# A change to a kernel

A Trainium2 kernel in Tile for eight cores. Each change is traced through the code before it is run; then its result is given, and at the end why.

## The inputs

From the reference program:

~~~python
kernel_name = 'mk_xattn_seq_d1_seqx_r8_24beea'
~~~

The reference program's inputs, by name, type and shape, before any split over the cores:

~~~text
x: bfloat16 [4, 256, 160]
ctx_2048: bfloat16 [4, 1601, 256]
fside_S_0: bfloat16 [256]
L0_xattn_W_q: bfloat16 [160, 160]
L0_xattn_W_k: bfloat16 [256, 160]
L0_xattn_W_v: bfloat16 [256, 160]
L0_xattn_W_k_ip: bfloat16 [256, 160]
L0_xattn_W_v_ip: bfloat16 [256, 160]
L0_xattn_W_out: bfloat16 [160, 160]
L0_xattn_b_out: bfloat16 [160]
~~~

## The kernel

This version passes the check below. Lines that stand in the diff are not repeated here, as marked.

~~~python
import numpy as np
import concourse.bass as bass
import concourse.tile as tile
from concourse import mybir
BF = mybir.dt.bfloat16
F32 = mybir.dt.float32
AF = mybir.ActivationFunctionType
OP = mybir.AluOpType
AX = mybir.AxisListType
NG, NJ = 5, 3
W = 280
UW = 269
SCALE = 8.0 ** -0.5
LN_SCALE = float(2.0 ** 20)
def input_shard_spec():
    b = ("core_a", "core_b")
    return {"x": (b, "hbm", None), "ctx_2048": (b, None, None), "fside_S_0": ("hbm",)}
def kernel(tc, ins, outs):
    nc = tc.nc
    out = outs[0]
    x, ctx, fs = ins["x"], ins["ctx_2048"], ins["fside_S_0"]
# ... lines 22 to 36 stand in the diff
        maskt = sb.tile([128, 4], F32, name="maskt")
        xt = sb.tile([128, 160], BF, name="xt")
        WQ = sb.tile([80, 2, 160], BF, name="WQ")
        WK = sb.tile([128, 2, 160], BF, name="WK")
        WVI = sb.tile([128, 2, 164], BF, name="WVI")
        WKI = sb.tile([128, 2, 160], BF, name="WKI")
        WVP = sb.tile([128, 2, 160], BF, name="WVP")
        WW = sb.tile([48, 5, 160], BF, name="WW")
# ... lines 45 to 87 stand in the diff
                    for r in range(4):
                        nc.tensor.matmul(q_ps[32 * r:32 * r + 32, g - lo, :], WQ[:, a, 32 * g:32 * g + 32], xT[:, a, :],
                                         start=(a == 0), stop=(a == 1), tile_position=(0, 32 * r), skip_group_check=True)
# ... lines 91 to 97 stand in the diff
        def transposes(s, tps, engs):
            for eh in range(2):
                for c in range(4):
                    nc.tensor.transpose(tps[eh][:, c, :], EC[0][:, 4 * s + c, 8:264].rearrange("p (e a) -> p a e", a=2)[:, eh, :], eye[:])
                engs[eh](ETs[s][:, eh], tps[eh])
        vcopy, acopy = nc.vector.tensor_copy, nc.scalar.copy
        def kproj(s, gs, kp, copy):
            for i, g in enumerate(gs):
                for eh in range(2):
                    for r in range(4):
                        nc.tensor.matmul(kp[32 * r:32 * r + 32, i, :], WK[:, eh, 32 * g:32 * g + 32],
                                         ETs[s][:, eh, r, :], start=(eh == 0), stop=(eh == 1),
                                         tile_position=(0, 32 * r), skip_group_check=True)
            copy(KG[gs[0]][:, s, :], kp[:, 0, :])
# ... lines 112 to 193 stand in the diff
                for eh in range(2):
                    for r in range(4):
# ... lines 196 to 232 stand in the diff
        ipn = sb.tile([128, 4], F32, name="ipn")
        lnb = sb.tile([128, 1], F32, name="lnb")
        nc.gpsimd.memset(lnb[:], float(0.5 * np.log(LN_SCALE)))
        lnh = sb.tile([128, 1], F32, name="lnh")
        nc.gpsimd.memset(lnh[:], float(0.5 * np.log(LN_SCALE) + np.log(0.5)))
        ones = sb.tile([128, 128], BF, name="ones")
        nc.gpsimd.memset(ones[:], 1.0)
        sq = sb.tile([128, 2, 4], BF, name="sq")
        nc.gpsimd.tensor_tensor(sq[:], ETT[:, :, 61:65], ETT[:, :, 61:65], OP.mult)
        def ip_setup():
            b = bank([128, 512], F32, "ips")
            ki = b[0:32, 0:40].rearrange("p (w g n) -> p w g n", w=2, g=5)
            for w, t in ((0, WKI), (1, WVP)):
                for g in range(NG):
                    for eh in range(2):
                        nc.tensor.matmul(ki[:, w, g, :], t[:, eh, 32 * g:32 * g + 32], ETT[:, eh, 61:65],
                                         start=(eh == 0), stop=(eh == 1), skip_group_check=True)
            for eh in range(2):
                nc.tensor.matmul(b[:, 48:52], ones[:], sq[:, eh, :], start=(eh == 0), stop=(eh == 1),
                                 skip_group_check=True)
            for j in range(4):
                nc.vector.tensor_scalar(KB[:, :, :, j, :], ki, maskt[0:32, j:j + 1], None, OP.mult)
            nc.vector.tensor_scalar(ipn[:], b[:, 48:52], 1e-24, None, OP.max)
            nc.scalar.activation(ipn[:], ipn[:], AF.Ln, scale=LN_SCALE)
            nc.scalar.activation(ipn[:], ipn[:], AF.Exp, scale=-0.5, bias=lnb[:])
            sip = b[:, 64:144]
            for g in range(NG):
# ... lines 260 to 331 stand in the diff
                nsq, rz, rz2, f, nm, zi = (st[:, i:i + 1] for i in range(6))
                nc.scalar.activation(junk[:], ub[:, e0:e0 + 256], AF.Square, accum_out=nsq)
                nc.vector.reciprocal(rz, ub[:, zc:zc + 1])
                nc.vector.tensor_scalar(Y[:, g, 8 * j:8 * j + 8], ub[:, vc:vc + 8], rz, None, OP.mult)
                nc.vector.tensor_tensor(rz2, rz, rz, OP.mult)
                nc.vector.tensor_scalar(f, nsq, rz2, 1e-24, OP.mult, OP.max)
                nc.scalar.activation(f, f, AF.Ln, scale=LN_SCALE)
                nc.scalar.activation(f, f, AF.Exp, scale=-0.5, bias=lnh[:])
                nc.vector.tensor_tensor(f, f, rz, OP.mult)
                fu = wk_pool.tile([128, 4], F32, name="ful", tag="ful", bufs=4)
                nc.vector.tensor_tensor(fu[:], ub[:, zc + 1:zc + 5], ipn[:], OP.mult)
                nc.vector.scalar_tensor_tensor(fu[:], fu[:], f, SIP[:, g, j, :], OP.mult, OP.add)
                nc.vector.tensor_reduce(nm, fu[:], AX.X, OP.max, negate=True)
# ... lines 345 to 390 stand in the diff
        nc.tensor.matmul(o_ps, yT[:, NG - 1, :], WW[:, NG - 1, :], start=False, stop=True)
        mine = sb.tile([128, 160], BF, name="mine")
        nc.vector.tensor_tensor(mine[:], o_ps, xb[:], OP.add)
        every = sb.tile([128, 8, 160], BF, name="every")
        with tc.collective(replica_groups=[list(range(8))], shared_outs=[every[:]], sems=1) as cc:
            (recv,) = cc.sems
            cc.remote_dma_broadcast_einops(every[:], mine[:], remote_sem=recv, repeat="R p f -> S p R f")
            cc.wait_inc(recv, 16, acquire=[every[:]])
        nc.sync.dma_start(out=out[:, :, :].rearrange("b (h p) o -> p (b h) o", p=128), in_=every[:])
~~~

## The check

Each version is built for the chip and then run in the instruction-level simulator with its race detector on. The run must end, and the outputs must be finite and agree with the reference within bounds. A version can fail by a data race, a semaphore race, a deadlock, NaN or inf, wrong values, a read of memory that it has not written, or a refusal by the build. The simulator fills memory that was never written with NaN and refuses most reads of bytes that still belong to an earlier tile. Tile gives a tile its slot at its first write; tiles of one tag take their slots in the order in which the code first writes them, while other ready work may be reordered; a deadlock over slots is found when the kernel is built.

## Change 1, to the kernel above

~~~diff
--- before.py
+++ after.py
@@ -22,15 +22,13 @@
     wq, wk, wv = ins["L0_xattn_W_q"], ins["L0_xattn_W_k"], ins["L0_xattn_W_v"]
     wki, wvi = ins["L0_xattn_W_k_ip"], ins["L0_xattn_W_v_ip"]
     wo, bo = ins["L0_xattn_W_out"], ins["L0_xattn_b_out"]
-    cc_ = (np.arange(128) % 32) // 8
-    mask_d = nc.inline_tensor((cc_[:, None] == np.arange(4)[None, :]).astype(np.float32), name="c_mask")
     from contextlib import ExitStack
     with ExitStack() as es:
         sb = es.enter_context(tc.tile_pool(name="sb", bufs=1))
         wk_pool = es.enter_context(tc.tile_pool(name="wkp", bufs=2))
         ps = es.enter_context(tc.tile_pool(name="ps", bufs=1, space=bass.MemoryType.PSUM))
-        def bank(shape, dt=F32, name="bk"):
-            return ps.tile(shape, dt, name=name, tag="u", bufs=4)
+        def bank(shape, dt=F32, name="bk", tag="ub"):
+            return ps.tile(shape, dt, name=name, tag=tag, bufs=2)
         EC = [sb.tile([128, 12, W], BF, name=f"EC{c}") for c in range(4)]
         main = ctx[0, 0:1536, :].rearrange("(p c) e -> p c e", c=12)
         eye = sb.tile([128, 128], BF, name="eye")
@@ -45,43 +43,46 @@
         fsb = sb.tile([128, 1], BF, name="fsb")
         bob = sb.tile([128, 160], BF, name="bob")
         tl = sb.tile([65, 256], BF, name="tl")
-        ET5 = sb.tile([128, 2, 5, W], BF, name="ET5")
+        ET5 = sb.tile([128, 10, W], BF, name="ET5")
         nc.scalar.preload_act_table_set("natural_log_exp_and_others")
         warm = sb.tile([128, 512], BF, name="warm")
         nc.vector.memset(warm[:], 0.0)
         nc.gpsimd.memset(eye[:], 1.0)
         nc.gpsimd.affine_select(eye[:], eye[:], [[-1, 128]], OP.is_equal, 0.0, base=0, channel_multiplier=1)
-        nc.sync.dma_start(out=xt[:], in_=x[0, :, :])
+        m16 = sb.tile([128, 4, 4], F32, name="m16")
+        nc.gpsimd.memset(m16[:], 1.0)
+        nc.gpsimd.affine_select(m16[:], m16[:], [[-8, 4], [-32, 4]], OP.is_ge, 0.0, base=0, channel_multiplier=1)
+        nc.gpsimd.affine_select(m16[:], m16[:], [[8, 4], [32, 4]], OP.is_ge, 0.0, base=7, channel_multiplier=-1)
+        nc.vector.tensor_reduce(maskt[:], m16[:], AX.X, OP.add)
+        nc.sync.dma_start(out=EC[0][:, 0:4, 8:264], in_=main[:, 0:4, :])
+        nc.scalar.dma_start(out=xt[:], in_=x[0, :, :])
+        nc.gpsimd.dma_start(out=tl[:], in_=ctx[0, 1536:1601, :])
         nc.sync.dma_start(out=WQ[:], in_=wq[:, :].rearrange("(p a) c -> p a c", a=2))
-        nc.sync.dma_start(out=EC[0][:, 0:4, 8:264], in_=main[:, 0:4, :])
-        nc.scalar.dma_start(out=maskt[:], in_=mask_d[:, :])
-        nc.sync.dma_start(out=WK[:], in_=wk[:, :].rearrange("(p a) c -> p a c", a=2))
+        nc.scalar.dma_start(out=WK[:], in_=wk[:, :].rearrange("(p a) c -> p a c", a=2))
         nc.sync.dma_start(out=EC[0][:, 4:8, 8:264], in_=main[:, 4:8, :])
-        nc.scalar.dma_start(out=tl[:], in_=ctx[0, 1536:1601, :])
         nc.scalar.dma_start(out=WVI[:, :, 0:160], in_=wv[:, :].rearrange("(p a) c -> p a c", a=2))
         nc.sync.dma_start(out=EC[0][:, 8:12, 8:264], in_=main[:, 8:12, :])
         nc.sync.dma_start(out=EC[1][:, :, 8:264], in_=main[:, :, :])
-        for j in range(4):
-            for hf in range(2):
-                nc.sync.dma_start(out=ET5[32 * j:32 * j + 32, hf, :, 8:264],
-                                  in_=ctx[0, 1536 + 32 * hf:1568 + 32 * hf, :].unsqueeze(1).to_broadcast([32, 5, 256]))
-        nc.gpsimd.dma_start(out=WKI[:], in_=wki[:, :].rearrange("(p a) c -> p a c", a=2))
-        nc.gpsimd.dma_start(out=WVP[:], in_=wvi[:, :].rearrange("(p a) c -> p a c", a=2))
-        nc.gpsimd.dma_start(out=WW[0:32, :, :], in_=wo[:, :].rearrange("(g p) o -> p g o", p=32))
-        nc.gpsimd.dma_start(out=fsb[:], in_=fs[:].rearrange("(p a) -> p a", a=1))
-        nc.gpsimd.dma_start(out=bob[:], in_=bo[:].partition_broadcast(128))
+        for k in range(2):
+            nc.sync.dma_start(out=ET5[64 * k:64 * k + 64, :, 8:264],
+                              in_=ctx[0, 1536:1600, :].unsqueeze(1).to_broadcast([64, 10, 256]))
+        nc.sync.dma_start(out=WKI[:], in_=wki[:, :].rearrange("(p a) c -> p a c", a=2))
+        nc.sync.dma_start(out=WVP[:], in_=wvi[:, :].rearrange("(p a) c -> p a c", a=2))
         nc.sync.dma_start(out=EC[2][:, :, 8:264], in_=main[:, :, :])
         nc.sync.dma_start(out=EC[3][:, :, 8:264], in_=main[:, :, :])
+        nc.sync.dma_start(out=WW[0:32, :, :], in_=wo[:, :].rearrange("(g p) o -> p g o", p=32))
+        nc.sync.dma_start(out=fsb[:], in_=fs[:].rearrange("(p a) -> p a", a=1))
+        nc.sync.dma_start(out=bob[:], in_=bo[:].partition_broadcast(128))
         for c in range(4):
             nc.gpsimd.memset(EC[c][:, :, 264:265], 1.0)
-        nc.gpsimd.memset(ET5[:, :, :, 264:265], 1.0)
-        wps = bank([128, 512], F32, "wps")
-        for _ in range(4):
-            nc.tensor.matmul(wps[:], warm[:, 0:128], warm[:], start=True, stop=True)
-        xT_ps = bank([80, 2, 128], BF, "xT_ps")
+        nc.gpsimd.memset(ET5[:, :, 264:265], 1.0)
+        wps = bank([128, 512], F32, "wps", "ua")
+        def warmup(k, n):
+            for _ in range(k):
+                nc.tensor.matmul(wps[:, 0:n], warm[:, 0:128], warm[:, 0:n], start=True, stop=True)
         xT = sb.tile([80, 2, 128], BF, name="xT")
         QR = sb.tile([128, 5, 128], BF, name="QR")
-        QB = sb.tile([128, 5, 4, 128], BF, name="QB")
+        QB = [sb.tile([128, 4, 128], BF, name=f"QB_{g}") for g in range(NG)]
         def qgroups(lo, hi, q_ps):
             for g in range(lo, hi):
                 for a in range(2):
@@ -91,7 +92,7 @@
             nc.vector.tensor_copy(QR[:, lo:hi, :], q_ps)
         def qmask(g):
             for j in range(4):
-                nc.vector.tensor_scalar(QB[:, g, j, :], QR[:, g, :], maskt[:, j:j + 1], None, OP.mult)
+                nc.vector.tensor_scalar(QB[g][:, j, :], QR[:, g, :], maskt[:, j:j + 1], None, OP.mult)
         ETs = [sb.tile([128, 2, 4, 128], BF, name=f"ET_{s}") for s in range(NJ)]
         KG = [sb.tile([128, NJ, 128], BF, name=f"KG_{g}") for g in range(NG)]
         VT = sb.tile([128, 12, 164], BF, name="VT")
@@ -112,82 +113,48 @@
         def slots(e, c0, c1):
             ap = EC[e][:, c0:c1, :]
             return bass.AP(tensor=ap.tensor, offset=ap.offset, ap=[ap.ap[0], [W, c1 - c0], [UW, 2], [1, 8]])
-        def vproj(c0, copy):
-            vp = bank([128, 3, 164], F32, "vp")
-            for i in range(3):
+        def vproj(c0, tag):
+            vp = bank([128, 2, 164], F32, "vp", tag)
+            for i in range(2):
                 c = c0 + i
                 for eh in range(2):
                     nc.tensor.matmul(vp[:, i, :], ETs[c // 4][:, eh, c % 4, :], WVI[:, eh, :],
                                      start=(eh == 0), stop=(eh == 1))
-            copy(VT[:, c0:c0 + 3, :], vp[:])
-        def fill_v(g, c0=0, c1=12):
-            for pr in range(2):
-                h = 4 * g + 2 * pr
-                nc.gpsimd.tensor_copy(slots(2 * (g % 2) + pr, c0, c1),
-                                      VT[:, c0:c1, 8 * h:8 * h + 16].rearrange("p c (k d) -> p c k d", k=2))
-        def fill_ip(cs, c0=0, c1=12):
-            for c in cs:
-                nc.gpsimd.tensor_copy(EC[c][:, c0:c1, 265:269], VT[:, c0:c1, 160:164])
+            vcopy(VT[:, c0:c0 + 2, :], vp[:])
+        def fill_v(g, pr, c0=0, c1=12):
+            h = 4 * g + 2 * pr
+            nc.gpsimd.tensor_copy(slots(2 * (g % 2) + pr, c0, c1),
+                                  VT[:, c0:c1, 8 * h:8 * h + 16].rearrange("p c (k d) -> p c k d", k=2))
+        def fill_ip(c, c0=0, c1=12):
+            nc.gpsimd.tensor_copy(EC[c][:, c0:c1, 265:269], VT[:, c0:c1, 160:164])
         PT = {}
         def scores(g, s):
             sc = ps.tile([128, 4, 512], F32, name="sc", tag="sc", bufs=1)
             for r in range(4):
                 nc.tensor.matmul(sc[:, r, :], KG[g][32 * r:32 * r + 32, s, :],
-                                 QB[32 * r:32 * r + 32, g].rearrange("p h s -> p (h s)"),
+                                 QB[g][32 * r:32 * r + 32].rearrange("p h s -> p (h s)"),
                                  start=True, stop=True, tile_position=(32 * r, 0))
-            pt = wk_pool.tile([128, 4, 4, 128], BF, name="pt", tag="pt", bufs=5)
+            pt = wk_pool.tile([128, 4, 4, 128], BF, name="pt", tag="pt", bufs=7)
             nc.scalar.activation(pt[:].rearrange("p r h s -> p r (h s)"), sc[:], AF.Exp, scale=SCALE)
             PT[g, s] = pt
         UB = {}
-        def umain(g, s):
-            if s == 0:
-                UB[g] = [bank([128, 512], F32, f"ub{j}") for j in range(4)]
-            for j in range(4):
+        PTT = {}
+        def umain(g, s, heads, stop=False):
+            for j in heads:
+                if s == 0:
+                    UB[g, j] = bank([128, 512], F32, f"ub{j}", "ua" if j < 2 else "ub")
                 e = EC[2 * (g % 2) + j // 2]
                 o = 0 if j % 2 == 0 else 8
                 for c in range(4):
-                    nc.tensor.matmul(UB[g][j][:, 0:UW], PT[g, s][:, c, j, :], e[:, 4 * s + c, o:o + UW],
-                                     start=(s == 0 and c == 0), stop=(s == NJ - 1 and c == 3))
-        def utail(g):
-            for half in range(2):
-                n = 32 if half == 0 else 29
-                for j in range(4):
-                    o = 0 if j % 2 == 0 else 8
-                    nc.tensor.matmul(UB[g][j][:, 0:UW], PTT["t"][32 * j:32 * j + n, half, g, :],
-                                     ET5[32 * j:32 * j + n, half, g, o:o + UW],
-                                     start=False, stop=False, tile_position=(32 * j, 0))
-        def half(n):
-            return bank([128, 4, 128], BF, n)
-        for a in range(2):
-            nc.tensor.transpose(xT_ps[:, a, :], xt[:].rearrange("p (c a) -> p a c", a=2)[:, a, :], eye[:])
-        vcopy(xT[:], xT_ps[:])
-        tp0 = [half("tp0")[:], half("tp0")[:]]
-        qgroups(0, 1, bank([128, 1, 128], F32, "q0")[:])
-        qmask(0)
-        transposes(0, tp0, (vcopy, acopy))
-        kproj(0, [0], bank([128, 1, 128], F32, "kp")[:], vcopy)
-        scores(0, 0)
-        transposes(1, [half("tp1")[:], half("tp1")[:]], (vcopy, acopy))
-        tt = bank([128, 2, 66], BF, "tt")
-        for eh in range(2):
-            nc.tensor.transpose(tt[:, eh, 0:65], tl[:].rearrange("p (e a) -> p a e", a=2)[:, eh, :], eye[0:65, 0:65])
-        ETT = sb.tile([128, 2, 65], BF, name="ETT")
-        nc.vector.tensor_copy(ETT[:], tt[:, :, 0:65])
-        nc.gpsimd.tensor_copy(WVI[:, :, 160:164], ETT[:, :, 61:65])
-        kproj(1, [0], bank([128, 1, 128], F32, "kp")[:], vcopy)
-        scores(0, 1)
-        transposes(2, [half("tp2")[:], half("tp2")[:]], (vcopy, acopy))
-        for c0 in (0, 3):
-            vproj(c0, vcopy)
-            fill_v(0, c0, c0 + 3)
-            fill_ip([0, 1], c0, c0 + 3)
-        kproj(2, [0], bank([128, 1, 128], F32, "kp")[:], vcopy)
-        scores(0, 2)
-        qgroups(1, 5, bank([128, 4, 128], F32, "q_ps")[:])
-        for c0 in (6, 9):
-            vproj(c0, vcopy)
-            fill_v(0, c0, c0 + 3)
-            fill_ip([0, 1], c0, c0 + 3)
+                    nc.tensor.matmul(UB[g, j][:, 0:UW], PT[g, s][:, c, j, :], e[:, 4 * s + c, o:o + UW],
+                                     start=(s == 0 and c == 0), stop=(stop and c == 3))
+        def utail(g, heads, stop=False):
+            for j in heads:
+                o = 0 if j % 2 == 0 else 8
+                k = 64 * (j % 2)
+                u = 2 * g + j // 2
+                nc.tensor.matmul(UB[g, j][:, 0:UW], PTT["t"][k:k + 61, u // 4, u % 4, :], ET5[k:k + 61, u, o:o + UW],
+                                 start=False, stop=stop, tile_position=(k, 0))
         def prep(g):
             kp = bank([128, NJ, 128], F32, "kp3")
             for s in range(NJ):
@@ -196,37 +163,75 @@
                         nc.tensor.matmul(kp[32 * r:32 * r + 32, s, :], WK[:, eh, 32 * g:32 * g + 32],
                                          ETs[s][:, eh, r, :], start=(eh == 0), stop=(eh == 1),
                                          tile_position=(0, 32 * r), skip_group_check=True)
-            nc.vector.tensor_copy(KG[g][:], kp[:])
+            vcopy(KG[g][:], kp[:])
             qmask(g)
-        KTB = sb.tile([64, 5, 4, 32], BF, name="KTB")
-        KTS = sb.tile([64, 5, 32], BF, name="KTS")
-        VTT = sb.tile([128, 2, 164], BF, name="VTT")
-        mis = bank([128, 512], F32, "mis")
-        kt_ps = mis[0:64, 328:488].rearrange("p (g t) -> p g t", g=5)
-        vt_ps = mis[:, 0:328].rearrange("p (h c) -> p h c", h=2)
+        warmup(5, 512)
+        xT_ps = bank([80, 2, 128], BF, "xT_ps", "ua")
+        tp0 = [bank([128, 4, 128], BF, "tp0")[:] for _ in range(2)]
+        transposes(0, tp0, (vcopy, acopy))
+        for a in range(2):
+            nc.tensor.transpose(xT_ps[:, a, :], xt[:].rearrange("p (c a) -> p a c", a=2)[:, a, :], eye[:])
+        vcopy(xT[:], xT_ps[:])
+        qgroups(0, 1, bank([128, 1, 128], F32, "q0", "ua")[:])
+        kproj(0, [0], bank([128, 1, 128], F32, "kp", "ua")[:], acopy)
+        qmask(0)
+        scores(0, 0)
+        tt = bank([128, 2, 66], BF, "tt", "ua")
+        for eh in range(2):
+            nc.tensor.transpose(tt[:, eh, 0:65], tl[:].rearrange("p (e a) -> p a e", a=2)[:, eh, :], eye[0:65, 0:65])
+        ETT = sb.tile([128, 2, 65], BF, name="ETT")
+        vcopy(ETT[:], tt[:, :, 0:65])
+        vcopy(WVI[:, :, 160:164], ETT[:, :, 61:65])
+        tp1 = bank([128, 2, 4, 128], BF, "tp1")
+        transposes(1, [tp1[:, 0], tp1[:, 1]], (vcopy, vcopy))
+        kproj(1, [0], bank([128, 1, 128], F32, "kp", "ub")[:], vcopy)
+        for c0 in (0, 2):
+            vproj(c0, "ua")
+            fill_v(0, 0, c0, c0 + 2)
+            fill_ip(0, c0, c0 + 2)
+        scores(0, 1)
+        tp2 = bank([128, 2, 4, 128], BF, "tp2")
+        transposes(2, [tp2[:, 0], tp2[:, 1]], (vcopy, vcopy))
+        kproj(2, [0], bank([128, 1, 128], F32, "kp", "ub")[:], vcopy)
+        scores(0, 2)
+        umain(0, 0, (0, 1))
+        for c0 in (4, 6):
+            vproj(c0, "ub")
+            fill_v(0, 0, c0, c0 + 2)
+            fill_ip(0, c0, c0 + 2)
+        umain(0, 1, (0, 1))
+        for c0 in (8, 10):
+            vproj(c0, "ub")
+            fill_v(0, 0, c0, c0 + 2)
+            fill_ip(0, c0, c0 + 2)
+        qgroups(1, 5, bank([128, 4, 128], F32, "q_ps")[:])
+        KTS = sb.tile([128, 5, 64], BF, name="KTS")
+        KTB = sb.tile([128, 5, 4, 64], BF, name="KTB")
+        VTT = sb.tile([128, 160], BF, name="VTT")
+        kt_ps = bank([128, 5, 64], F32, "kt_ps")
         for g in range(NG):
             for eh in range(2):
-                for r in range(2):
+                for r in range(4):
                     nc.tensor.matmul(kt_ps[32 * r:32 * r + 32, g, :], WK[:, eh, 32 * g:32 * g + 32],
-                                     ETT[:, eh, 32 * r:32 * r + 32], start=(eh == 0), stop=(eh == 1),
+                                     ETT[:, eh, 0:64], start=(eh == 0), stop=(eh == 1),
                                      tile_position=(0, 32 * r), skip_group_check=True)
-        for hf in range(2):
-            for eh in range(2):
-                for r in range(4):
-                    nc.tensor.matmul(vt_ps[32 * r:32 * r + 32, hf, :], ETT[:, eh, 32 * hf:32 * hf + 32],
-                                     WVI[:, eh, :], start=(eh == 0), stop=(eh == 1),
-                                     tile_position=(0, 32 * r), skip_group_check=True)
-        nc.vector.tensor_copy(KTS[:], kt_ps)
-        nc.vector.tensor_copy(VTT[:], vt_ps)
+        vcopy(KTS[:], kt_ps[:])
         for j in range(4):
-            nc.vector.tensor_scalar(KTB[:, :, j, :], KTS[:], maskt[0:64, j:j + 1], None, OP.mult)
-        nc.gpsimd.tensor_copy(ET5[:, :, :, 265:269], VTT[:, :, 160:164].unsqueeze(2).to_broadcast([128, 2, 5, 4]))
-        for j in range(4):
-            o = 0 if j % 2 == 0 else 269
-            nc.gpsimd.tensor_copy(
-                ET5[32 * j:32 * j + 32, :, :, o:o + 8],
-                VTT[32 * j:32 * j + 32, :, 0:160].rearrange("p h (g q) -> p h g q", g=5)[:, :, :, 8 * j:8 * j + 8])
+            nc.vector.tensor_scalar(KTB[:, :, j, :], KTS[:], maskt[:, j:j + 1], None, OP.mult)
+        fill_v(0, 1)
+        fill_ip(1)
+        umain(0, 2, (0, 1))
         prep(1)
+        vt_ps = bank([128, 164], F32, "vt_ps")
+        for eh in range(2):
+            for k in range(2):
+                nc.tensor.matmul(vt_ps[64 * k:64 * k + 64, :], ETT[:, eh, 0:64], WVI[:, eh, :],
+                                 start=(eh == 0), stop=(eh == 1), tile_position=(0, 64 * k), skip_group_check=True)
+        vcopy(VTT[:], vt_ps[:, 0:160])
+        vcopy(ET5[:, :, 265:269], vt_ps[:, 160:164].unsqueeze(1).to_broadcast([128, 10, 4]))
+        for k in range(2):
+            nc.gpsimd.tensor_copy(ET5[64 * k:64 * k + 64, :, 269 * k:269 * k + 8],
+                                  VTT[64 * k:64 * k + 64, :].rearrange("p (u d) -> p u d", u=10)[:, :, 8 * k:8 * k + 8])
         KB = sb.tile([32, 2, 5, 4, 4], BF, name="KB")
         SIP = sb.tile([128, 5, 4, 4], F32, name="SIP")
         Y = sb.tile([128, 5, 48], BF, name="Y")
@@ -260,72 +265,74 @@
                 nc.tensor.matmul(sip[:, 16 * g:16 * g + 16], QR[0:32, g, :], KB[:, 0, g].rearrange("p j n -> p (j n)"),
                                  start=True, stop=True, skip_group_check=True)
             nc.vector.tensor_scalar(SIP[:].rearrange("p g j n -> p (g j n)"), sip, SCALE, None, OP.mult)
-        PTT = {}
         def tails():
             sc = ps.tile([128, 4, 512], F32, name="sc", tag="sc", bufs=1)
-            for g in range(NG):
-                for r in range(2):
-                    nc.tensor.matmul(sc[:, r + 2 * (g // 4), 128 * (g % 4):128 * (g % 4) + 128],
-                                     KTB[32 * r:32 * r + 32, g].rearrange("p j t -> p (j t)"),
-                                     QR[32 * r:32 * r + 32, g, :],
-                                     start=True, stop=True, tile_position=(32 * r, 0))
-            ptt = sb.tile([128, 2, 5, 128], BF, name="ptt")
-            nc.scalar.activation(ptt[:, :, 0:4, :].rearrange("p h g s -> p h (g s)"), sc[:, 0:2, :], AF.Exp, scale=SCALE)
-            nc.scalar.activation(ptt[:, :, 4, :], sc[:, 2:4, 0:128], AF.Exp, scale=SCALE)
+            for u in range(10):
+                r = u % 4
+                nc.tensor.matmul(sc[:, r, 128 * (u // 4):128 * (u // 4) + 128],
+                                 KTB[32 * r:32 * r + 32, u // 2, 2 * (u % 2):2 * (u % 2) + 2].rearrange("p j t -> p (j t)"),
+                                 QR[32 * r:32 * r + 32, u // 2, :],
+                                 start=True, stop=True, tile_position=(32 * r, 0))
+            ptt = sb.tile([128, 3, 4, 128], BF, name="ptt")
+            nc.scalar.activation(ptt[:, 0:2].rearrange("p a r s -> p r a s"),
+                                 sc[:, :, 0:256].rearrange("p r (a s) -> p r a s", a=2), AF.Exp, scale=SCALE)
+            nc.scalar.activation(ptt[:, 2, 0:2], sc[:, 0:2, 256:384], AF.Exp, scale=SCALE)
             PTT["t"] = ptt
         fsf = sb.tile([128, 1], F32, name="fsf")
         nc.gpsimd.tensor_copy(fsf[:], fsb[:])
         xb = sb.tile([128, 160], F32, name="xb")
         nc.gpsimd.tensor_tensor(xb[:], xt[:], bob[:], OP.add)
         US = {}
-        def ucopy(g):
-            us = US[g] = wk_pool.tile([128, 2, 1064], F32, name="us", tag="us", bufs=2)
-            for j in range(4):
+        def ucopy(g, pr):
+            if pr == 0:
+                US[g] = wk_pool.tile([128, 2, 1064], F32, name="us", tag="us", bufs=2)
+            for j in (2 * pr, 2 * pr + 1):
                 b = (j % 2) * UW
-                nc.vector.tensor_copy(us[:, j // 2, b:b + UW], UB[g][j][:, 0:UW])
-        def finalize(g):
+                vcopy(US[g][:, pr, b:b + UW], UB[g, j][:, 0:UW])
+        def finalize(g, lo=0, hi=2):
+            n = hi - lo
             us = US[g]
             junk = wk_pool.tile([128, 256], F32, name="junk", tag="junk", bufs=2)
-            nsq = wk_pool.tile([128, 2, 2], F32, name="nsq", tag="nsq")
-            for j in range(4):
+            nsq = wk_pool.tile([128, n, 2], F32, name="nsq", tag="nsq")
+            for j in range(2 * lo, 2 * hi):
                 e0 = 8 if j % 2 == 0 else UW
                 ev = us[:, j // 2, e0:e0 + 256]
                 nc.vector.scalar_tensor_tensor(junk[:], ev, 1.0, ev, OP.mult, OP.mult,
-                                               accum_out=nsq[:, j // 2, j % 2:j % 2 + 1])
-            mid = us[:, :, 264:264 + 522].rearrange("p a (b k) -> p a b k", k=261)
+                                               accum_out=nsq[:, j // 2 - lo, j % 2:j % 2 + 1])
+            mid = us[:, lo:hi, 264:264 + 522].rearrange("p a (b k) -> p a b k", k=261)
             zv = mid[:, :, :, 0]
             ipv = mid[:, :, :, 1:5]
-            vv = us[:, :, 0:1060].rearrange("p a (b k) -> p a b k", k=530)[:, :, :, 0:8]
-            rz = wk_pool.tile([128, 2, 2], F32, name="rz", tag="rz")
+            vv = us[:, lo:hi, 0:1060].rearrange("p a (b k) -> p a b k", k=530)[:, :, :, 0:8]
+            rz = wk_pool.tile([128, n, 2], F32, name="rz", tag="rz")
             nc.vector.reciprocal(rz[:], zv)
-            n2 = wk_pool.tile([128, 2, 2], F32, name="n2", tag="n2")
+            n2 = wk_pool.tile([128, n, 2], F32, name="n2", tag="n2")
             nc.vector.tensor_tensor(n2[:], nsq[:], rz[:], OP.mult)
             nc.vector.tensor_tensor(n2[:], n2[:], rz[:], OP.mult)
             nc.vector.tensor_scalar(n2[:], n2[:], 1e-24, None, OP.max)
-            lf = wk_pool.tile([128, 2, 2], F32, name="lf", tag="lf")
+            lf = wk_pool.tile([128, n, 2], F32, name="lf", tag="lf")
             nc.scalar.activation(lf[:], n2[:], AF.Ln, scale=LN_SCALE)
             nc.scalar.activation(lf[:], lf[:], AF.Exp, scale=-0.5, bias=lnh[:])
-            nc.vector.tensor_tensor(Y[:, g, 0:32].rearrange("p (a b d) -> p a b d", a=2, b=2), vv,
-                                    rz[:].unsqueeze(3).to_broadcast([128, 2, 2, 8]), OP.mult)
+            nc.vector.tensor_tensor(Y[:, g, 16 * lo:16 * hi].rearrange("p (a b d) -> p a b d", a=n, b=2), vv,
+                                    rz[:].unsqueeze(3).to_broadcast([128, n, 2, 8]), OP.mult)
             nc.vector.tensor_tensor(lf[:], lf[:], rz[:], OP.mult)
-            fu = wk_pool.tile([128, 4, 4], F32, name="fu", tag="fu")
-            f4 = fu[:].rearrange("p (a b) n -> p a b n", a=2)
-            nc.vector.tensor_tensor(f4, ipv, lf[:].unsqueeze(3).to_broadcast([128, 2, 2, 4]), OP.mult)
-            nc.vector.tensor_tensor(fu[:], fu[:], ipn[:].unsqueeze(1).to_broadcast([128, 4, 4]), OP.mult)
-            nc.vector.tensor_tensor(fu[:], fu[:], SIP[:, g], OP.add)
-            mx = wk_pool.tile([128, 4], F32, name="mx", tag="mx")
+            fu = wk_pool.tile([128, 2 * n, 4], F32, name="fu", tag="fu")
+            f4 = fu[:].rearrange("p (a b) n -> p a b n", a=n)
+            nc.vector.tensor_tensor(f4, ipv, lf[:].unsqueeze(3).to_broadcast([128, n, 2, 4]), OP.mult)
+            nc.vector.tensor_tensor(fu[:], fu[:], ipn[:].unsqueeze(1).to_broadcast([128, 2 * n, 4]), OP.mult)
+            nc.vector.tensor_tensor(fu[:], fu[:], SIP[:, g, 2 * lo:2 * hi], OP.add)
+            mx = wk_pool.tile([128, 2 * n], F32, name="mx", tag="mx")
             nc.vector.tensor_reduce(mx[:], fu[:], AX.X, OP.max)
-            nc.vector.tensor_tensor(fu[:], fu[:], mx[:].unsqueeze(2).to_broadcast([128, 4, 4]), OP.subtract)
+            nc.vector.tensor_tensor(fu[:], fu[:], mx[:].unsqueeze(2).to_broadcast([128, 2 * n, 4]), OP.subtract)
             nc.scalar.activation(fu[:], fu[:], AF.Exp)
-            zi = wk_pool.tile([128, 4], F32, name="zi", tag="zi")
+            zi = wk_pool.tile([128, 2 * n], F32, name="zi", tag="zi")
             nc.vector.tensor_reduce(zi[:], fu[:], AX.X, OP.add)
             nc.vector.reciprocal(zi[:], zi[:])
             nc.vector.tensor_scalar(zi[:], zi[:], fsf[:], None, OP.mult)
-            nc.vector.tensor_tensor(Y[:, g, 32:48].rearrange("p (h n) -> p h n", h=4), fu[:],
-                                    zi[:].unsqueeze(2).to_broadcast([128, 4, 4]), OP.mult)
-        def finalize_last(g):
-            for j in range(4):
-                ub = UB[g][j]
+            nc.vector.tensor_tensor(Y[:, g, 32 + 8 * lo:32 + 8 * hi].rearrange("p (h n) -> p h n", h=2 * n), fu[:],
+                                    zi[:].unsqueeze(2).to_broadcast([128, 2 * n, 4]), OP.mult)
+        def finalize_last(g, heads):
+            for j in heads:
+                ub = UB[g, j]
                 e0, zc, vc = (8, 264, 0) if j % 2 == 0 else (0, 256, 261)
                 junk = wk_pool.tile([128, 256], F32, name="junkl", tag="junkl")
                 st = wk_pool.tile([128, 8], F32, name="st", tag="st", bufs=4)
@@ -345,46 +352,69 @@
                 nc.scalar.activation(fu[:], fu[:], AF.Exp, bias=nm, accum_out=zi)
                 nc.vector.reciprocal(zi, zi)
                 nc.vector.tensor_scalar(Y[:, g, 32 + 4 * j:36 + 4 * j], fu[:], zi, fsf[:], OP.mult, OP.mult)
-        order = [(g, s) for g in range(NG) for s in range(NJ)]
-        AHEAD = 3
-        for i, (g, s) in enumerate(order):
-            if i > 0 and i + AHEAD - 1 < len(order):
-                scores(*order[i + AHEAD - 1])
-            if s == 0 and g > 0:
-                if g + 1 < NG:
+        tails()
+        scores(1, 0)
+        umain(0, 0, (2, 3))
+        umain(0, 1, (2, 3))
+        scores(1, 1)
+        umain(0, 2, (2, 3))
+        utail(0, (0, 1), True)
+        ucopy(0, 0)
+        utail(0, (2, 3), True)
+        ucopy(0, 1)
+        for e in (2, 3):
+            fill_ip(e)
+            fill_v(1, e - 2)
+        fill_v(2, 0)
+        fill_v(2, 1)
+        scores(1, 2)
+        PAIRMAJOR = [(0, 0), (0, 1), (0, 2), (1, 0), (1, 1), (1, 2)]
+        MIXED = [(0, 0), (0, 1), (1, 0), (1, 1), (0, 2), (1, 2)]
+        for g in range(1, NG):
+            last = g == NG - 1
+            for k, (pr, s) in enumerate(PAIRMAJOR if g > 2 else MIXED):
+                hs = (2 * pr, 2 * pr + 1)
+                if last and pr == 1:
+                    break
+                if k == 1 and not last:
                     prep(g + 1)
-                if g == 1:
+                if k == 2 and g == 1:
                     ip_setup()
-                finalize(g - 1)
-            if i == 1:
-                tails()
-                fill_ip([2, 3])
-                fill_v(1)
-            if s == NJ - 1:
-                utail(g)
-            umain(g, s)
-            if s == NJ - 1:
-                if g < NG - 1:
-                    ucopy(g)
+                if k % 2 == 1 and not last:
+                    scores(g + 1, k // 2)
+                if s == 2:
+                    utail(g, hs)
+                umain(g, s, hs, s == 2)
+                if k == 1:
+                    finalize(g - 1)
+                if s == 2:
+                    ucopy(g, pr)
                     if g + 2 < NG:
-                        fill_v(g + 2)
-                else:
-                    fin = ps.tile([128, 4, 512], F32, name="fin", tag="sc", bufs=1)
-                    yT_ps = fin[0:48, 0, 0:320].bitcast(BF).rearrange("p (g s) -> p g s", g=5)
-                    yT = sb.tile([48, 5, 128], BF, name="yT")
-                    o_ps = fin[:, 1, 0:160]
-                    for lo, hi, bk in ((0, 3, 2), (3, 5, 3)):
-                        vw = fin[32:48, bk, 0:160 * (hi - lo)].rearrange("p (g o) -> p g o", o=160)
-                        for q in range(lo, hi):
-                            nc.tensor.matmul(vw[:, q - lo, :], KB[:, 1, q].rearrange("p j n -> p (j n)"), WW[0:32, q, :],
-                                             start=True, stop=True, tile_position=(0, 32))
-                        nc.vector.tensor_copy(WW[32:48, lo:hi, :], vw)
-                    for q in range(NG - 1):
-                        nc.tensor.transpose(yT_ps[:, q, :], Y[:, q, :], eye[:])
-                    nc.vector.tensor_copy(yT[:, 0:4], yT_ps[:, 0:4])
-                    for q in range(NG - 1):
-                        nc.tensor.matmul(o_ps, yT[:, q, :], WW[:, q, :], start=(q == 0), stop=False)
-                    finalize_last(g)
+                        fill_v(g + 2, pr)
+            if last:
+                for j in (2, 3):
+                    umain(g, 0, (j,))
+                    if j == 2:
+                        finalize(g, 0, 1)
+                        fin = ps.tile([128, 4, 512], F32, name="fin", tag="sc", bufs=1)
+                        yT_ps = fin[0:48, 0, 0:320].bitcast(BF).rearrange("p (g s) -> p g s", g=5)
+                        yT = sb.tile([48, 5, 128], BF, name="yT")
+                        o_ps = fin[:, 1, 0:160]
+                        for lo, hi, bk in ((0, 3, 2), (3, 5, 3)):
+                            vw = fin[32:48, bk, 0:160 * (hi - lo)].rearrange("p (g o) -> p g o", o=160)
+                            for q in range(lo, hi):
+                                nc.tensor.matmul(vw[:, q - lo, :], KB[:, 1, q].rearrange("p j n -> p (j n)"), WW[0:32, q, :],
+                                                 start=True, stop=True, tile_position=(0, 32))
+                            vcopy(WW[32:48, lo:hi, :], vw)
+                        for q in range(NG - 1):
+                            nc.tensor.transpose(yT_ps[:, q, :], Y[:, q, :], eye[:])
+                        vcopy(yT[:, 0:4], yT_ps[:, 0:4])
+                        for q in range(NG - 1):
+                            nc.tensor.matmul(o_ps, yT[:, q, :], WW[:, q, :], start=(q == 0), stop=False)
+                    umain(g, 1, (j,))
+                    utail(g, (j,))
+                    umain(g, 2, (j,), True)
+                    finalize_last(g, (j,))
         yT2 = fin[0:48, 2, 0:64].bitcast(BF)
         nc.tensor.transpose(yT2, Y[:, NG - 1, :], eye[:])
         nc.vector.tensor_copy(yT[:, NG - 1, :], yT2)
~~~

### Trace

**1. The diff in order.**
- `mask_d` goes. `bank` takes a tag, with "ua" and "ub" at bufs=2 each.
- `ET5` becomes [128,10,W].
- `maskt` comes from `m16` by two selects and a reduce. The DMAs are reordered.
- `wps` goes to "ua". `QB` is split per group.
- `vproj` takes two chunks. `fill_v` and `fill_ip` go per pair. pt bufs is 7.
- `UB` is keyed by (g, j). `umain` and `utail` take heads.
- `tp1` and `tp2` each pack two halves in one bank.
- `KTS`, `KTB`, `VTT` and the `ET5` fills change shape. `tails` and `ptt` are repacked.
- `ucopy` and `finalize` work on pairs. The main loop is rewritten with new call places for `prep`, `ip_setup` and `finalize`.

**2. PSUM space.** "ua" takes 2 banks, "ub" 2, and "sc" 4 (4 × 2048 B), so 8 of 8. The largest single-bank tile, `tp1`, is 2·4·128·2 = 2048 B, exactly one bank. `vp` is 2·164·4 = 1312 B and `kt_ps` is 5·64·4 = 1280 B. All fit.

**3. Mask.** The first select keeps p − 8j − 32q >= 0. The second keeps 7 − p + 8j + 32q >= 0. A 1 stays where 8j + 32q <= p <= 8j + 32q + 7. Summing over q gives (p%32)//8 == j: for p = 45, j = 1 and q = 1 give a difference of 5, so it is kept. This equals the old constant, and the sum is in F32.

**4. Does the tail packing agree between `tails` and `utail`?** For u = 5: r = 1, and column 128 of bank 1 receives KTB rows 32:64, group 2, heads 2 and 3. The output partition is 64·(j%2)+t. `utail` for g = 2, j = 3 takes k = 64, u = 5 and reads `PTT["t"][64:125, 1, 1]`. The first activation writes a = 1, r = 1 there. For u = 9: r = 1, columns 256:384, and the second activation puts it in `ptt[:, 2, 1]`, which is read as u//4 = 2, u%4 = 1. Row tile r always writes bank r, so two row tiles never share a bank. The packing agrees.

**5. `ET5` values.** Head j of group g needs V columns 32g+8j = 16u + 8(j%2). The copy takes `[:, :, 8k:8k+8]` of 16-wide blocks into columns 269k. k = 0 gives 0:8 with o = 0, and k = 1 gives 269:277 with o = 8. `utail` reads up to column 276, and columns 8:264, 264 and 265:269 are all written. In `vt_ps` the k = 0 and k = 1 groups lie in different quadrants, so their `start` flags do not clear each other, as the Trainium skill's PSUM page states for zero regions.

**6. Can the "ua"/"ub" order lock?** The "ua" order is wps, xT_ps, q0, kp, tt, vp(0), vp(2), UB[0,0], UB[0,1]. The pair is released by `ucopy(0, 0)`, whose inputs come through "ub" tiles kt_ps and vt_ps, both written before UB[0,2]. The "ub" order is tp0, tp0, tp1, kp, tp2, kp, vp(4..10), q_ps, kt_ps, kp3, vt_ps, UB[0,2], UB[0,3], then kp3 of group 2, then "ips", then UB[1,2]. UB[0,2] and UB[0,3] need nothing allocated later in order to reach `ucopy(0, 1)`. No cycle shows there.

**7. pt slots.** Scores (0,0) to (1,2) take six and (2,0) takes the seventh. (2,1) reuses the slot of (0,0), whose last reader `umain(0, 0, (2, 3))` stands earlier. At g = 3, at most groups 3 and 4 are live, six tiles. This fits.

**8. EC refills.** `fill_v(2, 0)` rewrites the EC[0] slots after `umain(0, 2, (0, 1))` in the text. `fill_v(g + 2, pr)` stands after s == 2 of the same pair, the last trip of that pair in both orders. The WAR edges are in the right direction.

**9. Accumulation flags.** For g = 0 the stop comes from `utail(0, (0, 1), True)` after `umain(0, 2, ...)`. For g >= 1 `utail` comes before the stopping `umain`. Each bank has one `start`, at s == 0, c == 0. These are consistent.

**10. The loop for g = 1, by hand.** The order is MIXED.
- k = 0, (0,0): `umain(1, 0, (0, 1), False)`.
- k = 1, (0,1): `prep(2)`, `scores(2, 0)`, `umain(1, 1, (0, 1), False)`, then `if k == 1: finalize(g - 1)`, which is `finalize(0)`.
- k = 2, (1,0): `if k == 2 and g == 1: ip_setup()`, then `umain(1, 0, (2, 3))`.

Question: what does `finalize(0)` read, and who wrote it? It reads `ipn[:].unsqueeze(1)...` in `nc.vector.tensor_tensor(fu[:], fu[:], ipn[:]..., OP.mult)` and then `SIP[:, g, 2 * lo:2 * hi]`. The writers of `ipn` are the `tensor_scalar(ipn[:], b[:, 48:52], ...)` and the two activations, all inside `ip_setup`. The only writer of `SIP` is the last line of `ip_setup`. Its sole call is at k == 2, one trip after the read. In the old text `ip_setup()` stood directly before `finalize(g - 1)`.

**11. Could scheduling rescue it?** Dependencies are recorded in the order in which the code writes instructions. A read traced before the write yields at best a write-after-read edge, which makes the `ip_setup` writes wait for that read. No RAW edge leads from `ip_setup` to `finalize(0)`. Neither tile is memset beforehand. At the multiply, `ipn` has no writer, nor any slot from a first write. This is an unwritten read on every schedule.

**12. Remaining places.** `finalize(1)` at g = 2 and later ones follow `ip_setup`. `finalize(4, 0, 1)` has n = 1 and slices 0:16 and 32:40 of Y. `finalize_last` for j = 2 and 3 writes 16:32 and 40:48, so Y is complete. `fin` takes the "sc" slot after the last scores of group 4, and `KB` is written by then.

**13. Weighing.** The packing, slots and flags close. One fault is left, and it is certain: `finalize(0)` consumes `ipn` and `SIP` before `ip_setup` is emitted. NaN or wrong values would only follow from that read. The forecast is a failure reported as a read of memory never written, at the `ipn` operand of group 0.

Verdict before the run: it reads memory that it has not written, or goes out of bounds (chance of passing: 3 in 100).

### Result

The version read memory that it had not written, or went out of bounds.

~~~text
concourse.bass_interp.WorkerFailure: Worker process crashed during simulation: 1 (exit code 1), 2 (exit code 1), 3 (exit code 1), 4 (exit code 1), 5 (exit code 1), 6 (exit code 1), 7 (exit code 1), 8 (exit code 1)
Worker 1 raised RuntimeError: Attempt to read data for sbuf tensor ipn_485 (id: 51) accessed memory that's uninitialized
(The other workers' errors are in this exception's `raised`, and on stderr.)
~~~

## Trying a fix

Step 10 found this fault: `ipn_485`, refused as uninitialized on worker 1, is the `ipn` that `finalize(0)` multiplies by before `ip_setup()`. A repair must emit `ip_setup()` before it; calling it at `k == 1` also covers `SIP` and keeps "ips" between group 2's kp3 and UB[1,2].

~~~diff
--- before.py
+++ after.py
@@ -379,5 +379,5 @@
                 if k == 1 and not last:
                     prep(g + 1)
-                if k == 2 and g == 1:
+                if k == 1 and g == 1:
                     ip_setup()
                 if k % 2 == 1 and not last:
~~~

At g = 1, k = 1 the order becomes `prep(2)`, `ip_setup()`, `scores(2, 0)`, `umain`, `finalize(0)`, so `ipn`, `SIP` and `KB` have writers before every reader. The "ub" order is unchanged, and both "ub" banks were released to it by `ucopy(0, 0)`'s counterpart `ucopy(0, 1)`. No tile is added. What remains is a second fault that the early crash hid in the repacked tails or the last group; the hand checks of those close. Chance of passing: 88 in 100.

The patched version passed the check.

The run confirms that the one moved condition removes the fault and that no second one showed; the patched version was not run on a chip. It cures the fault, since `finalize(0)` now depends on the writers of both `ipn` and `SIP`. It gives up the later place of the setup, whose work now stands before `scores(2, 0)` and `umain(1, 1, (0, 1))` in the code. By the code, a call directly before `finalize(g - 1)` on that trip would also serve (not run).

## Why change 1 failed

The deciding rule is that a read is tied only to writes emitted before it. It comes from the language's dependency tracking. Before the change these lines were protected because `ip_setup()` stood directly before `finalize(g - 1)`. By the code a chip would be harmed too: group 0's weights in `Y[:, 0, 32:48]` would be computed from whatever bytes SBUF held (not run).

The trace in hindsight. The forecast was right, by the right cause. Steps 10 and 11 decided it, the first by running the trips of `MIXED` by hand and the second by closing the escape through reordering.

The result settles one doubt around step 11: the build did not refuse a tile that is read before its first write, and the simulator reported the read. The patched version passed with only the condition of the `ip_setup()` call changed. In the simulator this supports the closings on slots, mask, tail packing and `EC` refills in steps 2 to 9 and 12, though no run tested those hunks alone.

To carry over. When a loop body is rewritten so that a one-time setup call and its first consumer hang on separate trip conditions, run the first trips by hand and confirm that the setup is emitted before the first read of each tile it writes.
